# A change to a kernel

A Trainium2 kernel in raw Bass. Each change is traced through the code before it is run; then its result is given, and at the end why.

## The kernel

This version passes the check below. Parts that the changes do not touch are left out, as marked.

~~~python
import math
from contextlib import ExitStack
import concourse.bass as bass
from concourse import mybir
import numpy as np
F32 = mybir.dt.float32
BF16 = mybir.dt.bfloat16
I32 = mybir.dt.int32
ALU = mybir.AluOpType
ACT = mybir.ActivationFunctionType
AX = mybir.AxisListType
P = 128
N = 6250
E = 100000
F = 256
FC = F // P
NT = -(-N // P)
NPAD = NT * P
NLAST = N - (NT - 1) * P
ET = -(-E // P)
ETB = -(-ET // P)
G = 8
ITERS = -(-(ET + NT - 1) // (2 * G))
NPAIR = ITERS * 2 * G
AG = 2 * G
GROUPS = NPAIR // AG
PCOL = ETB * P
NODST = 1 << 20
BIG = 1.0e30
EPS = 1e-5
HEADS = 8
HD = F // HEADS
EDIM = 64
EXPERTS = 8
# ... lines 35 to 37 left out
PART = NT // 4 // 2 * 2
PARTS = [(p * PART, NT if p == 3 else (p + 1) * PART) for p in range(4)]
class Sem:
    def __init__(self, handle):
        self.h, self.base = handle, 0
    def next(self):
        self.base += 1
        return self.base
def node_tiles(eng, lo=0, hi=NT):
# ... lines 47 to 52 left out
    for part, (lo, hi) in enumerate(PARTS):
# ... lines 54 to 86 left out
def _build(nc, t, out, top):
    uses = {}
    def sb(name, shape, dt=F32, ctx=top):
        uses[name] = uses.get(name, 0) + 1
        return ctx.enter_context(nc.sbuf_tensor(f"{name}_{uses[name]}", shape, dt))
    def sem(name):
        return Sem(top.enter_context(nc.semaphore(name)))
# ... lines 94 to 106 left out
    ps = [top.enter_context(nc.psum_tensor(f"ps{i}", [P, 512], F32)) for i in range(8)]
    ident = sb("ident", [P, P])
    iota_f = sb("iota_f", [P, P])
    ones = sb("ones", [P, P])
    excl = sb("excl", [P, P])
    psrc = sb("psrc", [P, PCOL], I32)
    pdl = sb("pdl", [P, PCOL])
    plast = sb("plast", [P, PCOL])
    prow = sb("prow", [2, PCOL], I32)
    order_i = sb("order_i", [1, NT], I32)
    u_cols = sb("u_cols", [P, NT, 4])
    dinv = sb("dinv", [P, NT])
# ... lines 119 to 128 left out
    resid = dram("resid", [NPAD, F])
# ... lines 130 to 135 left out
    edge_table = dram("edge_table", [PCOL, 2 * P])
    LIMB = F + 2
    TROW = 3 * LIMB + 10
    tables = [dram(f"node_limbs{k}", [NPAD, TROW], BF16) for k in range(2)]
    x_padded = dram("x_padded", [NPAD, F])
# ... lines 141 to 143 left out
    start_table = dram("start_table", [PCOL * HEADS, P])
    v_step = sem("v_step")
    row_sem = [sem(f"row_landed{s}") for s in range(2 * G)]
# ... lines 147 to 153 stand in the diff
    root_ready, root_done = sem("root_ready"), sem("root_done")
    roots = [0]
    class Rsqrt:
        def __init__(self, var, res, tmp):
            self.var, self.res, self.tmp, self.n = var, res, tmp, roots[0] + 1
            roots[0] += 1
        def scalar(self, a):
            a.wait_ge(root_ready.h, self.n)
            a.activation(self.res, self.var, ACT.Sqrt).then_inc(root_done.h, 1)
        def vector(self, v):
            var, res, tmp = self.var, self.res, self.tmp
            v.nop().then_inc(root_ready.h, 1)
            v.wait_ge(root_done.h, self.n)
            v.reciprocal(tmp, res).then_inc(v_step.h, 1)
            v.wait_ge(v_step.h, v_step.next())
            v.tensor_tensor(res, tmp, tmp, ALU.mult).then_inc(v_step.h, 1)
            v.wait_ge(v_step.h, v_step.next())
            v.tensor_tensor(res, res, var, ALU.mult).then_inc(v_step.h, 1)
# ... lines 172 to 174 left out
            v.tensor_tensor(res, res, tmp, ALU.mult).then_inc(v_step.h, 1)
# ... lines 176 to 181 left out
    def node_tiles_of(eng, q, many=G):
        return in_registers(eng, prow[0:1, bass.ds(q * many, many)], NT - 1)
    shares = ExitStack()
    shared = sb("shared", [P, max(EXPERTS * FC * HID, NT * F)], F32, shares)
    run_start = shared[:, 0:ETB * P].rearrange("p (b l) -> p b l", l=P)
    acc = shared[:, 0:NT * (F + 1)].rearrange("p (d f) -> p d f", f=F + 1)
    bigs = ExitStack()
    feat = sb("feat", [P, NT, F], F32, bigs)
    vecs = sb("vecs", [P, 3, 3, FC], F32, bigs)
    lhs = sb("lhs", [P, 2, FC, P], F32, bigs)
    gain = sb("gain", [P, FC], F32, bigs)
    shift = sb("shift", [P, FC], F32, bigs)
# ... lines 194 to 199 stand in the diff
            col_i = sb("col_i", [P, 1], I32, ctx)
            pv_i = sb("pv_i", [P, ETB], I32, ctx)
            col_f = sb("col_f", [P, 1], F32, ctx)
            pv = sb("pv", [P, ETB], F32, ctx)
            edges_i = sb("edges_i", [P, ETB, 2, P], I32, ctx)
            edges_f = sb("edges_f", [P, ETB, 2 * P], F32, ctx)
            tmp = sb("tmp", [P, ETB, P], F32, ctx)
            mm = sb("mm", [P, 2, ETB], F32, ctx)
            mm_i = sb("mm_i", [P, 2, ETB], I32, ctx)
# ... lines 209 to 224 left out
            lastf = sb("lastf", [P, ETB, P], F32, ctx)
            drow = sb("drow", [P, ETB, 2], F32, ctx)
            consts, padded, edges_in = sem("consts"), sem("padded"), sem("edges_in")
# ... lines 228 to 230 left out
            pairs_ready, pairs_turned = sem("pairs_ready"), sem("pairs_turned")
            full = (ETB - 1) * P * P
            lastb = ETB - 1
            rows = (E - full) // P
            rest = E - full - rows * P
            block = nc.Block()
            with block as block:
                @block.gpsimd
                def _(g):
                    g.iota(iota_i[:], [[1, P]], base=0, channel_multiplier=0).then_inc(consts.h, 1)
                    g.iota(col_i[:], [[0, 1]], base=0, channel_multiplier=1).then_inc(consts.h, 1)
                    g.iota(pv_i[:], [[P, ETB]], base=0, channel_multiplier=1).then_inc(consts.h, 1)
                    g.memset(edges_i[:, lastb, 0, :], 0).then_inc(padded.h, 1)
                    g.memset(edges_i[:, lastb, 1, :], NODST).then_inc(padded.h, 1)
                    g.memset(ones[:], 1.0).then_inc(consts.h, 1)
                    g.memset(feat[:, NT - 1, :], 0.0).then_inc(padded.h, 1)
                    g.wait_ge(tiles_found.h, 1)
                    g.wait_ge(stored.h, stored.base + 16)
                    for b in range(ETB):
                        g.indirect_dma_start(pair_edges[:, b, :], None, edge_table,
                                             bass.IndirectOffsetOnAxis(ap=tile_i[:, b:b + 1], axis=0)).then_inc(pairs_in.h, 16)
                @block.sync
                def _(sp):
                    sp.wait_ge(padded.h, 2)
                    for k, a in enumerate((t["src"], t["dst"])):
                        sp.dma_start(edges_i[:, 0:lastb, k, :], a[0:full].rearrange("(b p l) -> p b l", p=P, l=P)).then_inc(edges_in.h, 16)
                        sp.dma_start(edges_i[0:rows, lastb, k, :], a[full:full + rows * P].rearrange("(p l) -> p l", l=P)).then_inc(edges_in.h, 16)
                        sp.dma_start(edges_i[rows:rows + 1, lastb, k, P - rest:P], a[E - rest:E].rearrange("(p l) -> p l", p=1)).then_inc(edges_in.h, 16)
                    sp.wait_ge(padded.h, 3)
                    load_rows(sp, feat, t["x"], x_loaded)
                    sp.wait_ge(table_ready.h, 1)
                    sp.dma_start(edge_table.rearrange("(b p) c -> p b c", p=P), edges_f[:]).then_inc(stored.h, 16)
                @block.vector
                def _(v):
# ... lines 265 to 321 left out
                    v.tensor_tensor_scan(upto[:], ones[:, 0:NT], n_row, 0.0, ALU.mult, ALU.add).then_inc(v_step.h, 1)
# ... lines 323 to 326 left out
                    v.tensor_tensor(first_row, first_row, upto[:], ALU.subtract).then_inc(v_step.h, 1)
                    v.wait_ge(v_step.h, v_step.next())
                    v.tensor_tensor(steps[:], sorted_rows[:, 1:3, 1:NT], sorted_rows[:, 1:3, 0:NT - 1], ALU.subtract).then_inc(v_step.h, 1)
                    v.tensor_tensor(passed[:], upto[:].rearrange("p (b d) -> p b d", b=1).to_broadcast([P, ETB, NT]),
                                    pv[:].rearrange("p (b d) -> p b d", d=1).to_broadcast([P, ETB, NT]), ALU.is_le).then_inc(v_step.h, 1)
# ... lines 332 to 334 left out
                    for k, res in ((0, tile_of[:]), (1, dp)):
                        v.tensor_tensor(taken[:], passed[:, :, 0:NT - 1], steps[:, k:k + 1, :].to_broadcast([P, ETB, NT - 1]), ALU.mult).then_inc(v_step.h, 1)
# ... lines 337 to 343 left out
                    v.scalar_tensor_tensor(tile_of[:], passed[:, :, NT - 1], float(4 * PCOL), tile_of[:], ALU.mult, ALU.add).then_inc(v_step.h, 1)
                    v.wait_ge(v_step.h, v_step.next())
                    v.tensor_scalar(tile_of[:], tile_of[:], float(PCOL - 1), 0.0, ALU.min, ALU.max).then_inc(v_step.h, 1)
                    v.wait_ge(v_step.h, v_step.next())
                    v.tensor_copy(tile_i[:], tile_of[:]).then_inc(tiles_found.h, 1)
                    v.tensor_scalar(small[:, 5, :], dp, float(P), None, ALU.mult).then_inc(v_step.h, 1)
# ... lines 350 to 379 stand in the diff
                        pe.wait_ge(reach_ready.h, k + 1)
                        for b in range(ETB):
                            mm = pe.matmul(ps[0][:, k * NT:(k + 1) * NT], ones[:], reach[:, k, b, :], start=(b == 0), stop=(b == ETB - 1))
                    mm.then_inc(counted.h, 1)
                    pe.wait_ge(keyed.h, 1)
                    for k in range(3):
                        pe.matmul(ps[1][0:NT, k:k + 1], counts[0:1, k, :], ones[0:1, 0:1], start=True, stop=True)
                    pe.matmul(ps[1][0:NT, 3:4], key[0:1, :], ones[0:1, 0:1], start=True, stop=True).then_inc(key_turned.h, 1)
                    pe.wait_ge(place_ready.h, 1)
                    pe.matmul(ps[2][:, 0:3 * NT], ones[0:NT, :], placed[:].rearrange("p k j -> p (k j)"), start=True, stop=True).then_inc(sorted_ready.h, 1)
                    pe.wait_ge(pairs_ready.h, 1)
                    for b in range(ETB):
                        pe.transpose(ps[b][:, 0:P], pair_edges[:, b, 0:P], ident[:])
                        pe.transpose(ps[b][:, P:2 * P], pair_dst[:, b, :], ident[:])
                        pe.transpose(ps[b][:, 2 * P:3 * P], lastf[:, b, :], ident[:])
                        pe.matmul(ps[b][0:2, 3 * P:4 * P], drow[:, b, :], ident[:], start=True, stop=True).then_inc(pairs_turned.h, 1)
            stored.base += 16
# ... lines 397 to 404 stand in the diff
            cnt = sb("cnt", [P, PCOL], F32, ctx)
            cnt_t = sb("cnt_t", [P, ETB, P], F32, ctx)
            hit = sb("hit", [P, ETB, NT], F32, ctx)
            drow_f = sb("drow_f", [1, PCOL], F32, ctx)
            dcol = sb("dcol", [P, ETB], F32, ctx)
            tile_row = sb("tile_row", [P, PCOL], F32, ctx)
# ... lines 411 to 416 stand in the diff
            root = Rsqrt(deg[:], dinv[:], tmp[:])
            with nc.Block() as block:
                @block.sync
# ... lines 420 to 439 stand in the diff
                        v.tensor_copy(cnt[:, bass.ds(i * 2 * G, 2 * G)], ps[k][:, 0:2 * G]).then_inc(count_out.h, 1)
                    mark(0, 0)
# ... lines 442 to 453 left out
                    v.tensor_copy(tile_row[:, 512:PCOL], ps[6][:, 0:PCOL - 512]).then_inc(v_step.h, 1)
# ... lines 455 to 457 left out
                    v.tensor_tensor(differs[:, 1:PCOL], tile_row[:, 1:PCOL], tile_row[:, 0:PCOL - 1], ALU.not_equal).then_inc(v_step.h, 1)
                    v.wait_ge(v_step.h, v_step.next())
                    v.memset(change[:, :, 0:1], -BIG).then_inc(v_step.h, 1)
                    v.wait_ge(v_step.h, v_step.next())
                    v.tensor_scalar(change[:, :, 1:AG + 1], differs[:, 0:NPAIR].rearrange("p (n j) -> p n j", j=AG), -BIG, None, ALU.mult).then_inc(v_step.h, 1)
                    v.wait_ge(v_step.h, v_step.next())
# ... lines 464 to 479 stand in the diff
                        if not isinstance(i, int) or i >= 2:
                            a.wait_ge(hot_used.h, i - 1)
                        for b in range(FEW):
# ... lines 483 to 489 stand in the diff
                        for k in range(2):
                            mark_few(2 * j + k, k)
                    root.scalar(a)
                @block.tensor
                def _(pe):
                    pe.wait_ge(row_ready.h, 1)
                    pe.matmul(ps[5][:], ones[0:1, :], drow_f[:, 0:512], start=True, stop=True)
                    pe.matmul(ps[6][:, 0:PCOL - 512], ones[0:1, :], drow_f[:, 512:PCOL], start=True, stop=True)
                    for b in range(ETB):
                        mm = pe.matmul(ps[7][:, b:b + 1], drow_f[0:1, b * P:(b + 1) * P], ones[0:1, 0:1], start=True, stop=True)
                    mm.then_inc(col_ready.h, 1)
                    with pe.Fori(0, ITERS // 2) as j:
                        for k in range(2):
# ... lines 503 to 509 stand in the diff
                        mm = pe.transpose(ps[2 + b // 4][:, b % 4 * P:(b % 4 + 1) * P], cnt[:, b * P:(b + 1) * P], ident[:])
                    mm.then_inc(cnt_turned.h, 1)
# ... lines 512 to 516 left out
    class NodeNorm:
        def __init__(self, ctx, name, parts):
            self.stats = sb(name + "_stats", [P, NT, 6], F32, ctx)
# ... lines 520 to 526 left out
        def stats_of(self, v, src, part=0):
            lo, hi = self.parts[part]
            with v.Fori(lo, hi) as d:
                v.bn_stats(self.stats[:, bass.ds(d, 1), :], src[:, bass.ds(d, 1), :]).then_inc(self.seen.h, 1)
            v.wait_ge(self.seen.h, hi)
            mean_e, sq_e, mean_o, sq_o = (self.stats[:, lo:hi, j] for j in (1, 2, 4, 5))
            mean, tmp, var = self.mean[:, lo:hi], self.tmp[:, lo:hi], self.var[:, lo:hi]
            v.tensor_tensor(tmp, mean_e, mean_o, ALU.subtract).then_inc(v_step.h, 1)
            v.wait_ge(v_step.h, v_step.next())
            v.tensor_tensor(mean, mean_e, mean_o, ALU.add).then_inc(v_step.h, 1)
# ... lines 537 to 548 left out
        def rows(self, v, src, dst, d, ready):
            v.tensor_scalar(dst, src[:, bass.ds(d, 1), :].rearrange("p a f -> p (a f)"), self.mean[:, bass.ds(d, 1)],
                            self.rstd[:, bass.ds(d, 1)], ALU.subtract, ALU.mult).then_inc(ready.h, 1)
# ... lines 552 to 576 left out
        for (lo, hi), root in zip(norm.parts, norm.roots):
# ... lines 578 to 591 left out
    class EdgeTerms:
        def __init__(self, sem):
            flat = feat[:].rearrange("p d f -> p (d f)")
# ... lines 595 to 633 left out
        def keep(self, a, i, h):
            a.wait_ge(self.turned.h, 2 * i + h + 1 + 2)
            a.wait_ge(self.multiplied.h, 2 * i + h + 1)
            a.activation(self.turned_rows[:, h].rearrange("p j n -> p (j n)"), ps[2][:], ACT.Copy).then_inc(self.kept.h, 1)
            a.wait_ge(self.multiplied.h, 2 * i + h + 1 + 2)
            a.activation(self.terms[:, bass.ds((2 * i + h) * G, G), :], self.out(h).rearrange("p (j e) -> p j e", e=HEADS), ACT.Copy).then_inc(self.stored.h, 1)
        def turn(self, pe, q, i, h):
            pe.wait_ge(self.landed[h].h, 16 * G * (i + 1))
            pe.wait_ge(self.kept.h, q + 2)
            for j in range(G // 2):
                mm = pe.transpose(ps[2][:, j * P:(j + 1) * P], self.rows[:, h, 2 * j:2 * j + 2, :].rearrange("p a c -> p (a c)"), ident[:])
            mm.then_inc(self.turned.h, 1)
        def multiply(self, pe, q, h):
            pe.wait_ge(self.kept.h, q + 1 + 2)
            pe.wait_ge(self.stored.h, q + 2)
            for j in range(G // 2):
                mm = pe.matmul(self.out(h)[:, j * 2 * HEADS:(j + 1) * 2 * HEADS], self.turned_rows[:, h, j, :], self.weights, start=True, stop=True)
            mm.then_inc(self.multiplied.h, 1)
# ... lines 652 to 746 stand in the diff
        LAG = 4
        FOUR = [4 + b % 4 for b in range(2 * G)]
        SIX = [2 + b for b in (0, 1, 2, 3, 4, 5, 0, 1, 2, 3, 4, 0, 1, 2, 3, 5)]
        with ExitStack() as ctx, PhaseSems() as sem:
            rows = sb("rows", [P, RING, TROW], BF16, ctx)
            hot = sb("hot", [P, 4, G, P], BF16, ctx)
            away = sb("away", [P, 2, G, P], F32, ctx)
            done = sb("done_tile", [P, F + 4], F32, ctx)
            rest = sb("rest", [P, F + 1], F32, ctx)
            limbs = sb("limbs", [P, TROW], BF16, ctx)
# ... lines 757 to 765 left out
            var = sb("bn_var", [P, FC], F32, ctx)
            rstd = sb("bn_rstd", [P, FC], F32, ctx)
            tmp = sb("bn_tmp", [P, FC], F32, ctx)
# ... lines 769 to 775 left out
            y_ready, t_ready, high_set, rest_set, middle_set, limbs_set = (sem(n) for n in ("y_ready", "t_ready", "high_set", "rest_set", "middle_set", "limbs_set"))
# ... lines 777 to 779 left out
            roots = [Rsqrt(var[:], rstd[:], tmp[:]) for _ in range(3)]
# ... lines 781 to 795 left out
            with nc.Block() as block:
                @block.gpsimd
                def _(g):
                    for k in range(3):
                        if k > 0:
                            g.wait_ge(limbs_kept.h, 16 * NT * k)
                        for n in range(NPAIR):
                            if k > 0 or n >= RING:
                                g.wait_ge(aggregated.h, k * NPAIR + n - RING + 1)
                            g.indirect_dma_start(rows[:, n % RING, :], None, tables[k % 2],
                                                 bass.IndirectOffsetOnAxis(ap=psrc[:, n:n + 1], axis=0)).then_inc(row_sem[n % RING].h, 16)
# ... lines 807 to 854 left out
                def _(v):
# ... lines 856 to 874 left out
                    def split(k, j, d):
                        v.wait_ge(high_set.h, k * NT + j + 1)
                        v.tensor_tensor(rest[:], rows_of(acc, d), limbs[:, 0:F + 1], ALU.subtract).then_inc(rest_set.h, 1)
                    def finish(k, j):
                        v.wait_ge(middle_set.h, k * NT + j + 1)
                        v.tensor_tensor(limbs[:, 2 * LIMB:2 * LIMB + F + 1], rest[:], limbs[:, LIMB:LIMB + F + 1], ALU.subtract).then_inc(limbs_set.h, 1)
                    def stats(k, j):
# ... lines 882 to 974 left out
                    def high(k, j):
                        d = placed_tile(a, j)
                        a.wait_ge(t_ready.h, k * NT + j + 1)
                        if not (k == 0 and isinstance(j, int) and j == 0):
                            a.wait_ge(limbs_kept.h, (k * NT + j) * 16)
                        a.activation(limbs[:, 0:F + 1], rows_of(acc, d), ACT.Copy).then_inc(high_set.h, 1)
                    def middle(k, j):
                        a.wait_ge(rest_set.h, k * NT + j + 1)
                        a.activation(limbs[:, LIMB:LIMB + F + 1], rest[:], ACT.Copy).then_inc(middle_set.h, 1)
# ... lines 984 to 1126 left out
    acc = acc[:, :, 0:F]
# ... lines 1128 to 1134 left out
    bias = sb("bias", [96, F], BF16, moe)
    expert_f = sb("expert_f", [96, 1], F32, moe)
    def route():
        CHUNKS = [(0, 4), (4, 9), (9, 17), (17, 27), (27, 38), (38, NT)]
        LAST = len(CHUNKS) - 1
# ... lines 1140 to 1151 left out
        with ExitStack() as ctx, PhaseSems() as sem:
# ... lines 1153 to 1177 left out
            node_i = sb("node_i", [P, NT], I32, ctx)
# ... lines 1179 to 1195 left out
            with nc.Block() as block:
# ... lines 1197 to 1222 left out
                def _(g):
                    g.iota(node_i[:], [[P, NT]], base=0, channel_multiplier=1).then_inc(numbered.h, 1)
                    g.wait_ge(numbered.h, 1)
                    for j in range(3):
                        if j:
                            g.wait_ge(lane.h, j)
                        g.iota(expert_i[32 * j:32 * j + 32, :], [[0, 1]], base=0, channel_multiplier=1).then_inc(lane.h, 1)
                    g.wait_ge(lane.h, 3)
                    for n, (lo, hi) in enumerate(CHUNKS):
                        g.wait_ge(slots_set.h, n + 1)
                        for d in range(lo, hi):
                            g.wait_ge(xn_set.h, d + 1)
                            for j in range(2):
                                g.indirect_dma_start(slot_rows, bass.IndirectOffsetOnAxis(ap=slots[:, j, d:d + 1], axis=0), feat[:, d, :], None).then_inc(scattered.h, 16)
                    g.wait_ge(scattered.h, 16 * 2 * NT)
# ... lines 1238 to 1474 left out
                def _(pe):
# ... lines 1476 to 1495 left out
                    def rank(n):
                        lo, hi = CHUNKS[n]
                        flat = both[:, lo:hi].rearrange("p d e -> p (d e)")
# ... lines 1499 to 1528 left out
    def experts():
        with ExitStack() as ctx:
# ... lines 1531 to 1555 left out
            with nc.Block() as block:
# ... lines 1557 to 1606 left out
                def _(a):
                    def scale_x(k, par):
                        e = a.value_load(tile_expert_i[0:1, bass.ds(k, 1)], min_val=0, max_val=EXPERTS - 1)
                        a.wait_ge(x_turned.h, k + 1)
                        for c in range(FC):
                            op = a.activation(xe[:, par, c, :], ps[par][:, c * P:(c + 1) * P], ACT.Identity,
                                              bias=lnb[:, c, bass.ds(e, 1)], scale=lng[:, c, bass.ds(e, 1)])
# ... lines 1614 to 1672 left out
    moe.close()
    bigs.close()
    shares.close()
    bigs = ExitStack()
    node_terms = sb("node_terms", [P, NT, HEADS], F32, bigs)
    xs = ExitStack()
# ... lines 1679 to 1713 stand in the diff
    def combine():
        with ExitStack() as ctx, PhaseSems() as sem:
            stats = sb("ln2_stats", [P, NT, 6], F32, ctx)
            mean = sb("ln2_mean", [P, NT], F32, ctx)
            var = sb("ln2_var", [P, NT], F32, ctx)
            rstd = sb("ln2_rstd", [P, NT], F32, ctx)
            tmp = sb("ln2_tmp", [P, NT], F32, ctx)
            expert_rows = sb("y_rows", [P, YRING, 2, F], F32, ctx)
            kept = sb("ft_rows", [P, KEPT, HCOLS], F32, ctx)
# ... lines 1723 to 1726 left out
            x_in = [sem(f"x2_in{c}") for c in range(len(SHARES))]
            ft_out = [sem(f"ft_out{k}") for k in range(KEPT)]
# ... lines 1729 to 1731 left out
            with nc.Block() as block:
                @block.sync
                def _(sp):
                    for c in range(FC):
                        sp.dma_start(wcat[:, c, 0:HCOLS].rearrange("p (h d) -> p h d", d=HROW)[:, :, 0:HD],
                                     t["L1_gnn_W_fc"][c * P:(c + 1) * P, :].rearrange("p (h d) -> p h d", d=HD)).then_inc(attn_in.h, 16)
                    for j, name in enumerate(("attn_h", "attn_t")):
                        sp.dma_start(attn[:, j, :], t[f"L1_gnn_{name}"].rearrange("(a h) d -> a (h d)", a=1).to_broadcast([P, F])).then_inc(attn_in.h, 16)
                    for c, (lo, hi) in enumerate(SHARES):
# ... lines 1741 to 1751 stand in the diff
                def _(g):
                    for d in range(NT):
                        if d >= YRING:
                            g.wait_ge(y_used.h, d - YRING + 1)
                        for j in range(2):
                            g.indirect_dma_start(expert_rows[:, d % YRING, j, :], None, slot_out,
                                                 bass.IndirectOffsetOnAxis(ap=out_slots[:, j, d:d + 1], axis=0)).then_inc(y_in[d % YRING].h, 16)
# ... lines 1759 to 1844 left out
    def attend():
        with ExitStack() as ctx:
            rows = sb("rows", [P, 4, AG, HCOLS], F32, ctx)
            hot = sb("hot", [P, 4, AG, P], F32, ctx)
# ... lines 1849 to 1900 left out
                def _(sp):
                    for n in range(GROUPS):
                        u = n % 4
                        if n >= 4:
                            sp.wait_ge(terms_used.h, n - 3)
                        sp.dma_start(edge_terms[:, u].rearrange("p j e -> p (j e)"), ee_table[:, n * AG * HEADS:(n + 1) * AG * HEADS]).then_inc(edge_terms_in[u].h, 16)
                        if n >= 2:
                            sp.wait_ge(scanned.h, n - 1)
                        sp.dma_start(starts[:, n % 2, :], start_table[n * P:(n + 1) * P, :]).then_inc(starts_in[n % 2].h, 16)
                @block.gpsimd
                def _(g):
                    for n in range(NPAIR):
                        u, b = n // AG % 4, n % AG
                        if n >= 4 * AG and n % 2 == 0:
                            g.wait_ge(summed.h, n // 2 - 2 * AG + 1)
                        g.indirect_dma_start(rows[:, u, b, :], None, attn_table,
                                             bass.IndirectOffsetOnAxis(ap=psrc[:, n:n + 1], axis=0)).then_inc(rows_in[u].h, 16)
# ... lines 1918 to 2185 left out
    ONE = NT // 7
    BW = ONE * P
    HALF = BW // 2
    BLOCKS = 7
    TAKE = N // 2 - 1
    assert NT % 7 == 0
    acc = sb("acc", [P, NT, F], F32, bigs)
# ... lines 2193 to 2264 left out
                def _(g):
                    g.iota(node_i[:], [[P, NT]], base=0, channel_multiplier=1).then_inc(numbered.h, 1)
# ... lines 2267 to 2296 left out
                    def finish(d):
                        v.scalar_tensor_tensor(acc[:, d, :], y_of(d), weight[:, d:d + 1], acc[:, d, :], ALU.mult, ALU.add).then_inc(out_set.h, 1)
# ... lines 2299 to 2523 left out
~~~

## The check

Each version is built for the chip and then run in the instruction-level simulator with its race detector on. The run must end, and the outputs must be finite and agree with the reference within bounds. A version can fail by a data race, a semaphore race, a deadlock, NaN or inf, wrong values, a read of memory that it has not written, or a refusal by the build. The simulator fills memory that was never written with NaN and refuses most reads of bytes that still belong to an earlier tile. The race detector takes semaphore waits and drains, with what follows from them, as order. Queue order serves between TensorE's matmuls and transposes, except in the row-tile case below; on another engine it does not order a compute instruction's write after an earlier compute instruction's read, whatever the distance. It also counts as data races, when nothing orders them, two engines on one PSUM bank and 32-partition quadrant, reads included; two matmuls from different row tiles of one tiling mode into one bank and quadrant; and two Pool instructions in which different Q7 cores both read or both write the same 16 partitions, the cores being counted from each operand's start partition. A wait on an engine's compute instruction covers its earlier compute instructions. Most reads of SBUF or PSUM bytes last written under another tensor's name are refused, padding included.

## Change 1, to the kernel above

~~~diff
--- before.py
+++ after.py
@@ -147,7 +147,7 @@
     idx_ready = sem("idx_ready")
     onehot_ready, aggregated, added = sem("onehot_ready"), sem("aggregated"), sem("added")
     loaded, stored, x_loaded = sem("loaded"), sem("stored"), sem("x_loaded")
-    starts_stored, x_kept = sem("starts_stored"), sem("x_kept")
+    starts_stored, x2_kept = sem("starts_stored"), sem("x_kept")
     turned, turned_out = sem("turned"), sem("turned_out")
     projected, projected_out = sem("projected"), sem("projected_out")
     credit = {turned: 2, turned_out: 2, projected: 2, projected_out: 2}
@@ -194,6 +194,48 @@
     def load_rows(sp, big, src, done):
         sp.dma_start(big[:, 0:NT - 1, :], src[0:(NT - 1) * P, :].rearrange("(d p) f -> p d f", p=P)).then_inc(done.h, 16)
         sp.dma_start(big[0:NLAST, NT - 1, :], src[(NT - 1) * P:N, :]).then_inc(done.h, 16)
+    ROOT_BITS = 0x5f3759df
+    def inverse_root(v, r, q, u):
+        half_bits = u.bitcast(I32)
+        v.tensor_scalar(half_bits, q.bitcast(I32), 1, None, ALU.arith_shift_right)
+        v.drain()
+        v.tensor_scalar(r.bitcast(I32), half_bits, -1.0, float(ROOT_BITS), ALU.mult, ALU.add)
+        for _ in range(3):
+            v.drain()
+            v.tensor_tensor(u, r, r, ALU.mult)
+            v.drain()
+            v.scalar_tensor_tensor(u, u, -0.5, q, ALU.mult, ALU.mult)
+            v.drain()
+            v.scalar_tensor_tensor(r, u, 1.5, r, ALU.add, ALU.mult)
+    def share_stats(v, stats, mean, var, rstd, tmp, lo, hi):
+        mean_e, sq_e, mean_o, sq_o = (stats[:, lo:hi, j] for j in (1, 2, 4, 5))
+        m, q, r, u = mean[:, lo:hi], var[:, lo:hi], rstd[:, lo:hi], tmp[:, lo:hi]
+        v.drain()
+        v.tensor_tensor(u, mean_e, mean_o, ALU.subtract)
+        v.tensor_tensor(m, mean_e, mean_o, ALU.add)
+        v.tensor_tensor(q, sq_e, sq_o, ALU.add)
+        v.drain()
+        v.tensor_tensor(u, u, u, ALU.mult)
+        v.tensor_scalar(m, m, 0.5, None, ALU.mult)
+        v.tensor_scalar(q, q, 1.0 / F, EPS, ALU.mult, ALU.add)
+        v.drain()
+        v.scalar_tensor_tensor(q, u, 0.25, q, ALU.mult, ALU.add)
+        v.drain()
+        inverse_root(v, r, q, u)
+        v.drain()
+    opening = ExitStack()
+    x_stats = sb("x_stats", [P, NT, 6], F32, opening)
+    x_mean = sb("x_mean", [P, NT], F32, opening)
+    x_var = sb("x_var", [P, NT], F32, opening)
+    x_rstd = sb("x_rstd", [P, NT], F32, opening)
+    x_tmp = sb("x_tmp", [P, NT], F32, opening)
+    iota_rep = sb("iota_rep", [P, P, 2 * G], BF16, opening)
+    pdl_b = sb("pdl_b", [P, PCOL], BF16, opening)
+    SEEN_EARLY = 22
+    x_kept = sem("x_padded_out")
+    def see_rows(v, lo, hi):
+        for d in range(lo, hi):
+            v.bn_stats(x_stats[:, d:d + 1, :], feat[:, d:d + 1, :])
     def edge_tables():
         with ExitStack() as ctx, PhaseSems() as sem:
             iota_i = sb("iota_i", [P, P], I32, ctx)
@@ -350,30 +392,38 @@
                     v.wait_ge(v_step.h, v_step.next())
                     v.tensor_scalar(drow[:, :, 1], tile_of[:], float(P), float(E - P), ALU.mult, ALU.min).then_inc(v_step.h, 1)
                     v.wait_ge(v_step.h, v_step.next())
+                    v.memset(lastf[:], 1.0).then_inc(v_step.h, 1)
+                    v.memset(run_start, -BIG).then_inc(v_step.h, 1)
+                    v_step.next()
+                    v.tensor_copy(iota_rep[:], iota_f[:].rearrange("p (n j) -> p n j", j=1).to_broadcast([P, P, 2 * G]))
+                    v.wait_ge(x_loaded.h, x_loaded.base + 32)
+                    see_rows(v, 0, SEEN_EARLY)
+                    v.wait_ge(v_step.h, v_step.next())
                     v.wait_ge(pairs_in.h, 16 * ETB)
                     v.tensor_tensor(pair_dst[:], pair_edges[:, :, P:2 * P],
                                     small[:, 5, :].rearrange("p (b l) -> p b l", l=1).to_broadcast([P, ETB, P]), ALU.subtract).then_inc(v_step.h, 1)
                     v.wait_ge(v_step.h, v_step.next())
-                    v.memset(lastf[:], 1.0).then_inc(v_step.h, 1)
-                    v.wait_ge(v_step.h, v_step.next())
-                    v.memset(run_start, -BIG).then_inc(v_step.h, 1)
-                    v.wait_ge(v_step.h, v_step.next())
                     v.tensor_tensor(lastf[:, :, 0:P - 1], pair_dst[:, :, 0:P - 1], pair_dst[:, :, 1:P], ALU.not_equal).then_inc(v_step.h, 1)
                     v.wait_ge(v_step.h, v_step.next())
                     v.tensor_scalar(run_start[:, :, 1:P], lastf[:, :, 0:P - 1], -BIG, None, ALU.mult).then_inc(v_step.h, 1)
                     v.wait_ge(v_step.h, v_step.next())
                     v.nop().then_inc(pairs_ready.h, 1)
-                    for b in range(ETB):
+                    for b in range(0, ETB, 2):
                         v.wait_ge(pairs_turned.h, b + 1)
                         c = slice(b * P, (b + 1) * P)
-                        v.tensor_copy(psrc[:, c], ps[b][:, 0:P]).then_inc(v_step.h, 1)
-                        v.wait_ge(v_step.h, v_step.next())
-                        v.tensor_copy(pdl[:, c], ps[b][:, P:2 * P]).then_inc(v_step.h, 1)
-                        v.wait_ge(v_step.h, v_step.next())
-                        v.tensor_copy(plast[:, c], ps[b][:, 2 * P:3 * P]).then_inc(v_step.h, 1)
-                        v.wait_ge(v_step.h, v_step.next())
-                        v.tensor_copy(prow[:, c], ps[b][0:2, 3 * P:4 * P]).then_inc(v_step.h, 1)
-                        v.wait_ge(v_step.h, v_step.next())
+                        v.tensor_copy(psrc[:, c], ps[b][:, 0:P])
+                        v.tensor_copy(pdl[:, c], ps[b][:, P:2 * P])
+                        v.tensor_copy(plast[:, c], ps[b][:, 2 * P:3 * P])
+                        v.tensor_copy(prow[:, c], ps[b][0:2, 3 * P:4 * P])
+                @block.scalar
+                def _(a):
+                    for b in range(1, ETB, 2):
+                        a.wait_ge(pairs_turned.h, b + 1)
+                        c = slice(b * P, (b + 1) * P)
+                        a.activation(psrc[:, c], ps[b][:, 0:P], ACT.Copy)
+                        a.activation(pdl[:, c], ps[b][:, P:2 * P], ACT.Copy)
+                        a.activation(plast[:, c], ps[b][:, 2 * P:3 * P], ACT.Copy)
+                        a.activation(prow[:, c], ps[b][0:2, 3 * P:4 * P], ACT.Copy)
                 @block.tensor
                 def _(pe):
                     for k in range(2):
@@ -397,8 +447,8 @@
     edge_tables()
     def degrees():
         with ExitStack() as ctx, PhaseSems() as sem:
-            hot = sb("hot", [P, 2, 2 * G, P], BF16, ctx)
-            FEW = 4
+            hot = sb("hot", [P, 2, P, 2 * G], BF16, ctx)
+            FEW = 2
             away = sb("away", [P, 2, FEW, P], F32, ctx)
             few_step, few_ready = sem("few_step"), sem("few_ready")
             ones_b = sb("ones_b", [P, 1], BF16, ctx)
@@ -411,6 +461,8 @@
             differs = sb("differs", [P, PCOL], F32, ctx)
             deg = sb("deg", [P, NT], F32, ctx)
             tmp = sb("deg_tmp", [P, NT], F32, ctx)
+            node_i = sb("node0_i", [P, NT], I32, ctx)
+            numbered, narrowed = sem("numbered0"), sem("pdl_narrowed")
             hot_ready, hot_used, count_out = sem("hot_ready"), sem("hot_used"), sem("count_out")
             row_ready, col_ready = sem("row_ready"), sem("col_ready")
             cnt_ready, cnt_turned, cnt_back, deg_ready = sem("cnt_ready"), sem("cnt_turned"), sem("cnt_back"), sem("deg_ready")
@@ -420,20 +472,25 @@
                 def _(sp):
                     for e in range(HEADS):
                         sp.dma_start(start_table.rearrange("(b p e) l -> e p b l", p=P, e=HEADS)[e], run_start).then_inc(starts_stored.h, 16)
+                    sp.dma_start(x_padded.rearrange("(d p) f -> p d f", p=P), feat[:]).then_inc(x_kept.h, 16)
                     sp.wait_ge(starts_stored.h, 16 * HEADS)
+                    sp.wait_ge(x_kept.h, 16)
+                @block.gpsimd
+                def _(g):
+                    g.iota(node_i[:], [[P, NT]], base=0, channel_multiplier=1).then_inc(numbered.h, 1)
                 @block.vector
                 def _(v):
-                    v.memset(ones_b[:], 1.0).then_inc(v_step.h, 1)
-                    v.wait_ge(v_step.h, v_step.next())
-                    v.memset(cnt[:], 0.0).then_inc(v_step.h, 1)
-                    v.wait_ge(v_step.h, v_step.next())
+                    v.tensor_copy(pdl_b[:], pdl[:])
+                    v.memset(ones_b[:], 1.0)
+                    v.memset(cnt[:], 0.0)
+                    v.drain()
                     v.tensor_copy(drow_f[:], prow[0:1, :]).then_inc(v_step.h, 1)
                     v.wait_ge(v_step.h, v_step.next())
                     v.nop().then_inc(row_ready.h, 1)
                     def mark(i, k):
                         many = 2 * G - FEW
-                        v.tensor_tensor(hot[:, k, 0:many], iota_f[:].rearrange("p (j n) -> p j n", j=1).to_broadcast([P, many, P]),
-                                        pdl[:, bass.ds(i * 2 * G, many)].rearrange("p (j n) -> p j n", n=1).to_broadcast([P, many, P]),
+                        v.tensor_tensor(hot[:, k, :, 0:many], iota_rep[:, :, 0:many],
+                                        pdl_b[:, bass.ds(i * 2 * G, many)].rearrange("p (n j) -> p n j", n=1).to_broadcast([P, P, many]),
                                         ALU.is_equal).then_inc(hot_ready.h, 1)
                     def keep(i, k):
                         v.wait_ge(hot_used.h, i + 1)
@@ -464,16 +521,26 @@
                     for b in range(ETB):
                         v.tensor_scalar(hit[:, b, :], iota_f[:, 0:NT], dcol[:, b:b + 1], None, ALU.is_equal).then_inc(v_step.h, 1)
                         v.wait_ge(v_step.h, v_step.next())
+                    see_rows(v, SEEN_EARLY, NT - 8)
+                    v.wait_ge(numbered.h, 1)
+                    v.memset(u_cols[:], 0.0)
+                    v.drain()
+                    v.tensor_copy(u_cols[:, :, 3], node_i[:])
+                    v.drain()
+                    v.tensor_scalar(u_cols[:, :, 2], u_cols[:, :, 3], float(N), None, ALU.is_lt)
                     v.wait_ge(cnt_turned.h, 1)
                     v.tensor_copy(cnt_t[:, 0:4, :], ps[2][:].rearrange("p (b l) -> p b l", l=P)).then_inc(v_step.h, 1)
                     v.wait_ge(v_step.h, v_step.next())
                     v.tensor_copy(cnt_t[:, 4:ETB, :], ps[3][:, 0:(ETB - 4) * P].rearrange("p (b l) -> p b l", l=P)).then_inc(v_step.h, 1)
                     v.wait_ge(v_step.h, v_step.next())
                     v.nop().then_inc(cnt_back.h, 1)
+                    see_rows(v, NT - 8, NT)
+                    share_stats(v, x_stats, x_mean, x_var, x_rstd, x_tmp, 0, NT)
                     v.wait_ge(deg_ready.h, 1)
                     v.tensor_scalar(deg[:], ps[4][:, 0:NT], 1.0, None, ALU.add).then_inc(v_step.h, 1)
                     v.wait_ge(v_step.h, v_step.next())
                     root.vector(v)
+                    v.tensor_tensor(acc[:, :, F], u_cols[:, :, 2], dinv[:], ALU.mult)
                 @block.scalar
                 def _(a):
                     def mark_few(i, k):
@@ -483,7 +550,7 @@
                             op = a.activation(away[:, k, b, :], iota_f[:], ACT.Abs, bias=pdl[:, bass.ds((i + 1) * 2 * G - FEW + b, 1)], scale=-1.0)
                         op.then_inc(few_step.h, 1)
                         a.wait_ge(few_step.h, i + 1)
-                        a.activation(hot[:, k, 2 * G - FEW:2 * G], away[:, k], ACT.Relu, bias=ones[:, 0:1], scale=-1.0).then_inc(few_ready.h, 1)
+                        a.activation(hot[:, k, :, 2 * G - FEW:2 * G].rearrange("p n j -> p j n"), away[:, k], ACT.Relu, bias=ones[:, 0:1], scale=-1.0).then_inc(few_ready.h, 1)
                     mark_few(0, 0)
                     mark_few(1, 1)
                     with a.Fori(1, ITERS // 2) as j:
@@ -503,7 +570,7 @@
                             pe.wait_ge(hot_ready.h, 2 * j + k + 1)
                             pe.wait_ge(few_ready.h, 2 * j + k + 1)
                             for b in range(2 * G):
-                                mm = pe.matmul(ps[k][:, b:b + 1], hot[:, k, b, :], ones_b[:], start=True, stop=True)
+                                mm = pe.matmul(ps[k][:, b:b + 1], hot[:, k, :, b], ones_b[:], start=True, stop=True)
                             mm.then_inc(hot_used.h, 1)
                     pe.wait_ge(cnt_ready.h, 1)
                     for b in range(ETB):
@@ -652,95 +719,89 @@
     def first_table():
         STEP = 4
         CHUNKS = [(lo, min(lo + STEP, NT)) for lo in range(0, NT, STEP)]
+        LAST = len(CHUNKS) - 1
+        KEPT = 4
         with ExitStack() as ctx, PhaseSems() as sem:
-            norm = NodeNorm(ctx, "ln0", PARTS)
             scale = sb("scale0", [P, NT], F32, ctx)
             offset = sb("offset0", [P, NT], F32, ctx)
             rest = sb("rest0", [P, 2, STEP, F + 1], F32, ctx)
-            limbs = sb("limbs0", [P, 2, STEP, TROW], BF16, ctx)
-            node_i = sb("node0_i", [P, NT], I32, ctx)
-            numbered, scale_ready, rows_set, ones_set = sem("numbered0"), sem("scale_ready"), sem("rows_set0"), sem("ones_set")
+            limbs = sb("limbs0", [P, KEPT, STEP, TROW], BF16, ctx)
+            padded, scale_ready, rows_set, rows_scaled = sem("padded0"), sem("scale_ready"), sem("rows_set0"), sem("rows_scaled0")
             high_set, rest_set, middle_set, limbs_set = sem("high_set0"), sem("rest_set0"), sem("middle_set0"), sem("limbs_set0")
-            kept = [sem(f"limbs_kept0{k}") for k in range(2)]
-            padded_out = sem("padded_out")
+            kept = [sem(f"limbs_kept0{k}") for k in range(KEPT)]
             with nc.Block() as block:
                 @block.gpsimd
                 def _(g):
-                    g.iota(node_i[:], [[P, NT]], base=0, channel_multiplier=1).then_inc(numbered.h, 1)
-                    g.memset(limbs[:], 0.0).then_inc(numbered.h, 1)
+                    flat = limbs[:].rearrange("p k d c -> p (k d) c")
+                    for l in range(3):
+                        g.memset(flat[:, :, l * LIMB + F + 1:(l + 1) * LIMB if l < 2 else TROW], 0.0).then_inc(padded.h, 1)
                 @block.sync
                 def _(sp):
-                    sp.wait_ge(x_loaded.h, x_loaded.base + 32)
-                    sp.dma_start(x_padded.rearrange("(d p) f -> p d f", p=P), feat[:]).then_inc(padded_out.h, 16)
+                    sp.wait_ge(padded.h, 3)
                     for n, (lo, hi) in enumerate(CHUNKS):
                         sp.wait_ge(limbs_set.h, n + 1)
-                        sp.dma_start(tables[0][lo * P:hi * P, :].rearrange("(d p) f -> p d f", p=P), limbs[:, n % 2, 0:hi - lo, :]).then_inc(kept[n % 2].h, 16)
-                    sp.wait_ge(kept[0].h, 16 * -(-len(CHUNKS) // 2))
-                    sp.wait_ge(kept[1].h, 16 * (len(CHUNKS) // 2))
-                    sp.wait_ge(padded_out.h, 16)
+                        sp.dma_start(tables[0][lo * P:hi * P, :].rearrange("(d p) f -> p d f", p=P), limbs[:, n % KEPT, 0:hi - lo, :]).then_inc(kept[n % KEPT].h, 16)
+                    for k in range(KEPT):
+                        sp.wait_ge(kept[k].h, 16 * len(range(k, len(CHUNKS), KEPT)))
                 @block.vector
                 def _(v):
-                    v.wait_ge(x_loaded.h, x_loaded.base + 32)
-                    v.wait_ge(numbered.h, 2)
-                    v.memset(u_cols[:], 0.0).then_inc(v_step.h, 1)
-                    v.wait_ge(v_step.h, v_step.next())
-                    v.tensor_copy(u_cols[:, :, 3], node_i[:]).then_inc(v_step.h, 1)
-                    v.wait_ge(v_step.h, v_step.next())
-                    v.tensor_scalar(u_cols[:, :, 2], u_cols[:, :, 3], float(N), None, ALU.is_lt).then_inc(v_step.h, 1)
-                    v.wait_ge(v_step.h, v_step.next())
-                    v.tensor_tensor(acc[:, :, F], u_cols[:, :, 2], dinv[:], ALU.mult).then_inc(ones_set.h, 1)
+                    v.tensor_tensor(scale[:], x_rstd[:], dinv[:], ALU.mult)
+                    v.drain()
+                    v.scalar_tensor_tensor(offset[:], x_mean[:], -1.0, scale[:], ALU.mult, ALU.mult).then_inc(scale_ready.h, 1)
+                    def rows(n):
+                        lo, hi = CHUNKS[n]
+                        for d in range(lo + (hi - lo) // 2, hi):
+                            op = v.tensor_scalar(acc[:, d, 0:F], feat[:, d, :], scale[:, d:d + 1], offset[:, d:d + 1], ALU.mult, ALU.add)
+                        op.then_inc(rows_scaled.h, 1)
                     def split(n):
                         lo, hi = CHUNKS[n]
                         v.wait_ge(high_set.h, n + 1)
-                        v.tensor_tensor(rest[:, n % 2, 0:hi - lo, :], acc[:, lo:hi, :], limbs[:, n % 2, 0:hi - lo, 0:F + 1], ALU.subtract).then_inc(rest_set.h, 1)
+                        v.tensor_tensor(rest[:, n % 2, 0:hi - lo, :], acc[:, lo:hi, :], limbs[:, n % KEPT, 0:hi - lo, 0:F + 1], ALU.subtract).then_inc(rest_set.h, 1)
                     def finish(n):
                         lo, hi = CHUNKS[n]
                         v.wait_ge(middle_set.h, n + 1)
-                        v.tensor_tensor(limbs[:, n % 2, 0:hi - lo, 2 * LIMB:2 * LIMB + F + 1], rest[:, n % 2, 0:hi - lo, :],
-                                        limbs[:, n % 2, 0:hi - lo, LIMB:LIMB + F + 1], ALU.subtract).then_inc(limbs_set.h, 1)
-                    todo = 0
-                    for part, (lo, hi) in enumerate(PARTS):
-                        norm.stats_of(v, feat, part)
-                        v.tensor_tensor(scale[:, lo:hi], norm.rstd[:, lo:hi], dinv[:, lo:hi], ALU.mult).then_inc(v_step.h, 1)
-                        v.wait_ge(v_step.h, v_step.next())
-                        v.scalar_tensor_tensor(offset[:, lo:hi], norm.mean[:, lo:hi], -1.0, scale[:, lo:hi], ALU.mult, ALU.mult).then_inc(scale_ready.h, 1)
-                        while todo < len(CHUNKS) and CHUNKS[todo][1] <= hi:
-                            split(todo)
-                            if todo:
-                                finish(todo - 1)
-                            todo += 1
-                    finish(todo - 1)
+                        v.tensor_tensor(limbs[:, n % KEPT, 0:hi - lo, 2 * LIMB:2 * LIMB + F + 1], rest[:, n % 2, 0:hi - lo, :],
+                                        limbs[:, n % KEPT, 0:hi - lo, LIMB:LIMB + F + 1], ALU.subtract).then_inc(limbs_set.h, 1)
+                    v.drain()
+                    rows(0)
+                    rows(1)
+                    for n in range(LAST + 1):
+                        split(n)
+                        if n + 2 <= LAST:
+                            rows(n + 2)
+                        if n:
+                            finish(n - 1)
+                    finish(LAST)
                 @block.scalar
                 def _(a):
                     def rows(n):
                         lo, hi = CHUNKS[n]
-                        for d in range(lo, hi):
+                        for d in range(lo, lo + (hi - lo) // 2):
                             op = a.activation(acc[:, d, 0:F], feat[:, d, :], ACT.Identity, bias=offset[:, d:d + 1], scale=scale[:, d:d + 1])
-                        op.then_inc(rows_set.h, 1)
+                        if hi - lo > 1:
+                            op.then_inc(rows_set.h, 1)
                     def high(n):
                         lo, hi = CHUNKS[n]
-                        a.wait_ge(rows_set.h, n + 1)
-                        if n >= 2:
-                            a.wait_ge(kept[n % 2].h, 16 * (n // 2))
-                        a.activation(limbs[:, n % 2, 0:hi - lo, 0:F + 1], acc[:, lo:hi, :], ACT.Copy).then_inc(high_set.h, 1)
+                        if hi - lo > 1:
+                            a.wait_ge(rows_set.h, n + 1)
+                        a.wait_ge(rows_scaled.h, n + 1)
+                        if n >= KEPT:
+                            a.wait_ge(kept[n % KEPT].h, 16 * (n // KEPT))
+                        a.activation(limbs[:, n % KEPT, 0:hi - lo, 0:F + 1], acc[:, lo:hi, :], ACT.Copy).then_inc(high_set.h, 1)
                     def middle(n):
                         lo, hi = CHUNKS[n]
                         a.wait_ge(rest_set.h, n + 1)
-                        a.activation(limbs[:, n % 2, 0:hi - lo, LIMB:LIMB + F + 1], rest[:, n % 2, 0:hi - lo, :], ACT.Copy).then_inc(middle_set.h, 1)
-                    a.wait_ge(ones_set.h, 1)
-                    todo = 0
-                    for part, (lo, hi) in enumerate(PARTS):
-                        norm.roots[part].scalar(a)
-                        a.wait_ge(scale_ready.h, part + 1)
-                        while todo < len(CHUNKS) and CHUNKS[todo][1] <= hi:
-                            rows(todo)
-                            high(todo)
-                            if todo:
-                                middle(todo - 1)
-                            todo += 1
-                    middle(todo - 1)
+                        a.activation(limbs[:, n % KEPT, 0:hi - lo, LIMB:LIMB + F + 1], rest[:, n % 2, 0:hi - lo, :], ACT.Copy).then_inc(middle_set.h, 1)
+                    a.wait_ge(scale_ready.h, 1)
+                    rows(0)
+                    for n in range(LAST + 1):
+                        high(n)
+                        if n < LAST:
+                            rows(n + 1)
+                        middle(n)
             x_loaded.base += 32
     first_table()
+    opening.close()
     def gcn():
         RING = 2 * G
         HALVES = 2 * ITERS
@@ -1679,35 +1740,6 @@
     acc = sb("acc", [P, NT, F], F32, xs)
     HCOLS = HEADS * HROW
     WCOLS = HCOLS + HEADS
-    ROOT_BITS = 0x5f3759df
-    def inverse_root(v, r, q, u):
-        half_bits = u.bitcast(I32)
-        v.tensor_scalar(half_bits, q.bitcast(I32), 1, None, ALU.arith_shift_right)
-        v.drain()
-        v.tensor_scalar(r.bitcast(I32), half_bits, -1.0, float(ROOT_BITS), ALU.mult, ALU.add)
-        for _ in range(3):
-            v.drain()
-            v.tensor_tensor(u, r, r, ALU.mult)
-            v.drain()
-            v.scalar_tensor_tensor(u, u, -0.5, q, ALU.mult, ALU.mult)
-            v.drain()
-            v.scalar_tensor_tensor(r, u, 1.5, r, ALU.add, ALU.mult)
-    def share_stats(v, stats, mean, var, rstd, tmp, lo, hi):
-        mean_e, sq_e, mean_o, sq_o = (stats[:, lo:hi, j] for j in (1, 2, 4, 5))
-        m, q, r, u = mean[:, lo:hi], var[:, lo:hi], rstd[:, lo:hi], tmp[:, lo:hi]
-        v.drain()
-        v.tensor_tensor(u, mean_e, mean_o, ALU.subtract)
-        v.tensor_tensor(m, mean_e, mean_o, ALU.add)
-        v.tensor_tensor(q, sq_e, sq_o, ALU.add)
-        v.drain()
-        v.tensor_tensor(u, u, u, ALU.mult)
-        v.tensor_scalar(m, m, 0.5, None, ALU.mult)
-        v.tensor_scalar(q, q, 1.0 / F, EPS, ALU.mult, ALU.add)
-        v.drain()
-        v.scalar_tensor_tensor(q, u, 0.25, q, ALU.mult, ALU.add)
-        v.drain()
-        inverse_root(v, r, q, u)
-        v.drain()
     SHARES = [(0, 6), (6, 15), (15, 25), (25, 35), (35, 43), (43, 47), (47, 49)]
     YRING = 8
     KEPT = 4
@@ -1741,11 +1773,11 @@
                         sp.dma_start(acc[:, lo:hi, :], resid[lo * P:hi * P, :].rearrange("(d p) f -> p d f", p=P)).then_inc(x_in[c].h, 16)
                     for lo, hi in SHARES:
                         sp.wait_ge(y_used.h, hi)
-                        sp.dma_start(resid[lo * P:hi * P, :].rearrange("(d p) f -> p d f", p=P), acc[:, lo:hi, :]).then_inc(x_kept.h, 16)
+                        sp.dma_start(resid[lo * P:hi * P, :].rearrange("(d p) f -> p d f", p=P), acc[:, lo:hi, :]).then_inc(x2_kept.h, 16)
                         for d in range(lo, hi):
                             sp.wait_ge(ft_ready.h, d + 1)
                             sp.dma_start(attn_table[d * P:(d + 1) * P, :], kept[:, d % KEPT, :]).then_inc(ft_out[d % KEPT].h, 16)
-                    sp.wait_ge(x_kept.h, 16 * len(SHARES))
+                    sp.wait_ge(x2_kept.h, 16 * len(SHARES))
                     for k in range(KEPT):
                         sp.wait_ge(ft_out[k].h, 16 * len(range(k, NT, KEPT)))
                 @block.gpsimd
~~~

### Trace

1. Hunks, in the diff's order.
   - Sems: the old `x_kept` handle becomes `x2_kept`; a new `x_kept` has name `x_padded_out`.
   - Helpers move up. The `opening` stack holds x_stats, x_mean, x_var, x_rstd, x_tmp, iota_rep (bf16) and pdl_b (bf16).
   - edge_tables: the two memsets move earlier; the iota_rep copy and bn_stats for 22 tiles are added; ps[b] is emptied by Vector for even b and Scalar for odd b.
   - degrees: `hot` is laid out [P,2,P,16] and FEW=2. Added are node_i, the store of feat to x_padded, u_cols, the statistics, and the write of `acc[:, :, F]`.
   - first_table: limbs ring of 4 slots, rest ring of 2, rows shared by Vector and Scalar, no Sqrt.
   - combine: `x2_kept` replaces the old name.

2. Sizes: NT=49, NLAST=106, ET=782, ETB=7, PCOL=896. TROW=3*258+10=784. `opening` holds 1176+4*196+4096+1792=7848 bytes per partition. limbs grows from 12544 to 25088 bytes. The total cannot be formed, since HID is not printed, but the growth is modest.

3. Memsets in edge_tables. Are two increments before one wait miscounted? `v_step.next()` is called once bare and once in the wait, so the wait asks for base+2 and both memsets are done. lastf and run_start are rewritten only after that. The copy reads iota_f, written by then as earlier steps need it. iota_rep holds 0..127, exact in bf16.

4. bn_stats, tiles 0..21. The wait is `x_loaded.base + 32`, base 0. Both loads are queued by SP after `padded` 3, before it waits on table_ready, so no cycle arises. The memset of the last feat tile is covered through that same chain.

5. Emptying ps[0..6]. Vector takes b=0,2,4,6 and Scalar takes b=1,3,5. Each waits `pairs_turned` b+1, and PE has then moved on to another bank. No bank sees both readers. Destination columns are disjoint. ScalarE may read fp32 from PSUM and write int32 to SBUF; the values are whole numbers.

6. hot layout. Vector writes `hot[:, k, :, 0:14]` and Scalar writes `hot[:, k, :, 14:16]`, seen as [P,2,128] to match away[:, k]. PE reads `hot[:, k, :, b]`, 128 columns with step 16, after hot_ready and few_ready. A bf16 stationary operand with step 16 is legal. pdl_b, ones_b and cnt are followed by `v.drain()` before the first mark. `bass.ds(i*16,14)` plus Scalar's columns (i+1)*16-2+b cover all sixteen.

7. u_cols. node_i comes from Pool, waited through `numbered` 1. memset, drain, column 3, drain, column 2; then the drains in share_stats precede the last read. x_stats ranges 0..22, 22..41 and 41..49 cover 49 tiles. share_stats opens with a drain and drains between dependent steps.

8. The new last write of Vector in degrees: `v.tensor_tensor(acc[:, :, F], ...)`. Which bytes? `acc = shared[:, 0:NT*(F+1)]` with rows of 257 floats, so the elements are 256, 513, 770, 1027 and on. `run_start = shared[:, 0:ETB*P]` is elements 0..895. Elements 256, 513 and 770 belong to both.

9. Who still reads run_start in this block? SP issues eight copies `sp.dma_start(start_table..., run_start).then_inc(starts_stored.h, 16)`, and only SP waits for `starts_stored` 16*HEADS=128. Does anything lead Vector there? Vector's printed waits on other engines are on hot_used (PE), numbered (Pool, one iota), cnt_turned and deg_ready (PE), and root_done (Scalar). The printed waits of PE, Pool and Scalar name row_ready, hot_ready, few_ready, few_step, cnt_ready and similar, none raised after SP's wait. Lines 442 to 453 and 455 to 457 are left out, unchanged from code in which the write stood in the next block and needed no such wait. Formerly the block's end, after SP's wait, separated the two; now they share a block. DMA reads of elements 256, 513 and 770 are unordered against Vector's write. In time the copies probably finish first, but no semaphore says so.

10. x_padded store reads feat while bn_stats reads it: reads only. SP waits x_kept 16 before the block ends.

11. first_table padding: columns [257:258], [515:516] and [773:784] of all slots; SP waits `padded` 3. The other columns are the three limbs of 257, each written before the store. Chunks: twelve of 4 tiles and (48,49). For chunk 12 Scalar has no row, both guards `hi - lo > 1` skip it, and Vector's range is 48..49. rows_set reaches 12, rows_scaled 13. Counts agree.

12. limbs slot reuse: high(4) waits kept[0] at 16, high(12) at 48; the stores number 4 on slot 0 and 3 on each other slot. This closes by `if n >= KEPT`.

13. rest slot reuse: still two slots. Take n=2. Vector's order is split(1), rows(3), finish(0), split(2). finish(0) reads rest[:,0] and split(2) writes it. split(2) waits high_set 3. high(2) waits rows_set 3 and rows_scaled 3; rows(2) was issued before finish(0). Scalar's middle(1) before it needs split(1), also before finish(0). Neither covers finish(0). Formerly high(2) waited kept[0], hence the store, hence limbs_set 1. With four slots that link goes: high(2) has no kept wait at all. For n=6 high waits for chunk 2's store, not chunk 4's. So an earlier Vector read and a later Vector write of rest have queue order alone, which the stated check does not accept.

14. Weighing. Deadlock is not seen, the values look right, and operands are legal. Two unordered pairs remain, both present on every schedule: first, in degrees, `acc[:, :, F]` over run_start while the start_table copies read it; second, in first_table, rest between finish(n-2) and split(n). The first is met earlier. The forecast is a data race on `shared`.

Verdict before the run: it fails with a data race (chance of passing: 4 in 100).

### Result

The version failed with a data race.

~~~text
RaceCondition: Single-core race (core 0)
WRITE(shared_1) without proper synchronization with prior op READ(shared_1) that updates starts_stored to 128, but this WRITE only waited on starts_stored >= 0. The prior op is SDMA packets on HWDGE queue of SP (qSPDynamicHW) engines 0,1,2,3,4,5,6,7,8,9,10,11,12,13,14,15 (#16 on engine 0).
Prior Instruction I-349 :  SP DMACopy out=[dt.float32@start_table_set+896:[[1024, 128], [131072, 7], [1, 128]]] in=[dt.float32@shared_1_set:[[16384, 128], [128, 7], [1, 128]]] queue=qSPDynamicHW mode=Copy oob_is_err=True cce_op=AluOpType.bypass single_packet=False ant_dge_precooked=True  update:S[starts_stored]+=16
Current Instruction I-531 : DVE TensorTensor wait:S[v_step]>=64 out=[dt.float32@shared_1_set+256:[[16384, 128], [257, 49]]] in=[dt.float32@u_cols_1_set+2:[[196, 128], [4, 49]], dt.float32@dinv_1_set:[[49, 128], [1, 49]]] op=AluOpType.mult 
~~~

## Trying a fix

Steps 8 and 9 found this: I-349 is the SP copy, I-531 the Vector write at `+256` stepping 257, lacking `starts_stored` 128. The repair waits there, the only overlapping write. Step 13's `rest` pair gets `limbs_set` n - 1, which counts finish(n-2).

~~~diff
--- before.py
+++ after.py
@@ -541,4 +541,5 @@
                     v.wait_ge(v_step.h, v_step.next())
                     root.vector(v)
+                    v.wait_ge(starts_stored.h, 16 * HEADS)
                     v.tensor_tensor(acc[:, :, F], u_cols[:, :, 2], dinv[:], ALU.mult)
                 @block.scalar
@@ -757,4 +758,6 @@
                         lo, hi = CHUNKS[n]
                         v.wait_ge(high_set.h, n + 1)
+                        if n >= 2:
+                            v.wait_ge(limbs_set.h, n - 1)
                         v.tensor_tensor(rest[:, n % 2, 0:hi - lo, :], acc[:, lo:hi, :], limbs[:, n % KEPT, 0:hi - lo, 0:F + 1], ALU.subtract).then_inc(rest_set.h, 1)
                     def finish(n):
~~~

The count 128 needs all eight copies, which wait for nothing from Vector in this block, so no cycle arises. finish(n-2) raises `limbs_set` to n - 1 and stands before split(n) in Vector's order, so that wait ends too; finish(n-2) has also waited for middle(n-2), the other reader. No space is added. The main risk is a later fault, in unprinted lines of the aggregation phase, that the first one hid. Chance of passing: 85 in 100.

The patched version passed the check.

The patched version passed in the simulator, though it was not run on a chip. Its two waits cure both unordered pairs, and each counts exactly the work it must. The `rest` hunk was not run alone, so its need rests on the code. That the guarded write is the only overlapping one in `degrees` cannot be read in full, since lines of that block are left out; the pass supports it. The write could also have stayed in `first_table`.

## Why change 1 failed

The deciding rule is the check's: only semaphore waits and drains, with what follows from them, give order between a DMA's read and an engine's later write. The Trainium skill's DMA page agrees: only the full semaphore count says that a DMA's data has landed. Before the change, SP's wait and the end of the `degrees` block protected these lines.

On a chip nothing orders the two either. A late copy would put wrong values into `start_table`. The copies start early in the block, so loss is unlikely; no run shows it.

The trace in hindsight. The forecast was right, and steps 8 and 9 decided it. Step 9 leaned on left-out lines 442 to 453 and 455 to 457; the message's ">= 0" settles that doubt. Step 13's second fault recounts correctly: `high(2)` has no `kept` wait, and `high(6)` waits only for chunk 2's store. The patched version does not have it, since split(n) waits for `limbs_set` at n - 1. That this pair alone would be reported was not run.

To carry over. When a write moves into an earlier block, compute its elements in the underlying buffer against every view of it that a DMA or another engine of that block still uses, and find the order that puts the write after that use: for a DMA, a wait for its full count, made by the writer or reached through another engine's semaphore. When a ring is deepened, recheck the shallower ring beside it that its waits also ordered.
